# A change to a kernel

A Trainium2 kernel in raw Bass. Each change is traced through the code before it is run; then its result is given, and at the end why.

## The inputs

The reference program's inputs, by name, type and shape:

~~~text
x: float32 [3125, 256]
src: int32 [50000]
dst: int32 [50000]
L0_gnn_W: float32 [256, 256]
L0_gnn_att_src: float32 [8, 32]
L0_gnn_att_dst: float32 [8, 32]
L0_gnn_bias: float32 [256]
L0_gnn_gamma: float32 [256]
L0_gnn_beta: float32 [256]
L0_ffn_router_w: float32 [8, 256]
L0_ffn_w1: float32 [8, 682, 256]
L0_ffn_w2: float32 [8, 256, 682]
L0_ffn_w3: float32 [8, 682, 256]
L1_gnn_W: float32 [256, 256]
L1_gnn_b: float32 [256]
L1_ffn_W_fx: float32 [256, 512]
L1_ffn_b_fx: float32 [512]
L1_ffn_W_x: float32 [256, 512]
L1_ffn_b_x: float32 [512]
L1_ffn_W_slice: float32 [64, 64]
L1_ffn_b_slice: float32 [64]
L1_ffn_W_q: float32 [64, 64]
L1_ffn_W_k: float32 [64, 64]
L1_ffn_W_v: float32 [64, 64]
L1_ffn_W_out: float32 [512, 256]
L1_ffn_b_out: float32 [256]
L1_ffn_temperature: float32 [1, 8, 1, 1]
~~~

## The kernel

This version passes the check below. Parts that the changes do not touch are left out, as marked.

~~~python
from contextlib import ExitStack
import numpy as np
import concourse.bass as bass
from concourse import mybir
F32 = mybir.dt.float32
F32R = mybir.dt.float32r
I32 = mybir.dt.int32
U32 = mybir.dt.uint32
ALU = mybir.AluOpType
ACT = mybir.ActivationFunctionType
AX = mybir.AxisListType.X
N, C, E = 3125, 256, 50000
P, NT = 125, 25
TB = 5
H, D = 8, 32
EP = 128
ET = 392
SB = 14
NB = ET // SB
Q, J = 98, 4
XW = C + H
RW = C + 2 * H
NO_ROW = ET * EP
NO_CHAIN = ET
BIG = 3e38
EPS = 1e-5
class Steps:
    def __init__(self, sem):
        self.sem, self.n, self.turn = sem, 0, None
# ... lines 30 to 33 left out
    def loop(self, turn, k):
        self.turn, self.k, self.first = turn, k, self.n
    def end(self, turns):
        assert self.n - self.first == self.k, (self.n - self.first, self.k)
        self.n, self.turn = self.first + self.k * turns, None
class Kernel:
    def __init__(self, nc, ctx, out, arrays):
        self.nc, self.ctx, self.out, self.a = nc, ctx, out, arrays
        self.opened = None
        self.steps = {e: Steps(self.sem(f"{e}_steps")) for e in ("pe", "act", "dve", "pool")}
    def sb(self, name, shape, dt=F32, ctx=None):
        return (ctx or self.ctx).enter_context(self.nc.sbuf_tensor(name, shape, dt))
    def sem(self, name):
        s = self.nc.semaphore(name)
        if self.opened is None:
            return self.ctx.enter_context(s)
        self.opened.append(self.layer.enter_context(s))
        return self.opened[-1]
# ... lines 52 to 64 left out
        return self.nc.dram_tensor(name, shape, dt, kind=SCRATCH).ap()
SCRATCH = "Internal"
def setup(k):
# ... lines 68 to 73 stand in the diff
    k.rstd = k.sb("rstd", [P, NT])
    k.node = k.sb("node", [P, NT])
    k.deg = k.sb("deg", [P, NT])
    k.main_rows = k.sb("main_row", [128, NT], I32)
    k.chain_rows = k.sb("chain_row", [128, NT], I32)
    k.main_row, k.chain_row = k.main_rows[0:P, :], k.chain_rows[0:P, :]
    k.start_row = k.sb("start_row", [P, NT], I32)
    k.src_e = k.sb("src_e", [EP, ET], I32)
    k.dstq = k.sb("dstq", [Q, J * EP])
# ... lines 83 to 88 stand in the diff
    k.xh_tab = k.dram("xh_tab", [N, XW])
    k.adst_tab = k.dram("adst_tab", [N, H])
    k.adst_edge = k.dram("adst_edge", [ET * EP, H])
    k.gate = k.sb("gate", [P, 2, NT])
    k.places = k.sb("place", [128, 2, NT], I32)
# ... lines 94 to 97 left out
    k.dst_pad = k.dram("dst_pad", [ET * EP])
    k.start_tab = k.dram("start_tab", [N + 1])
    k.parts = k.dram("parts", [ET * EP + 1, RW])
    k.chains = k.dram("chains", [ET + 1, RW])
def tile_of(a, t):
    return a[:, bass.ds(t, 1), :].rearrange("p a c -> p (a c)")
def first_phase(k):
    nc, st = k.nc, k.steps
    ctx = ExitStack()
    with ctx:
        sb = lambda n, s, d=F32: k.sb(n, s, d, ctx)
# ... lines 109 to 114 stand in the diff
        before = sb("before", [P, NT])
        tile = sb("tile", [P, NT])
        tiles_i = sb("tile_i", [128, NT], I32)
# ... lines 118 to 120 left out
        start, end, last = sb("start", [P, NT]), sb("end", [P, NT]), sb("last", [P, NT])
        last_i, has, t0, t1 = sb("last_i", [P, NT], I32), sb("has", [P, NT]), sb("t0", [P, NT]), sb("t1", [P, NT])
# ... lines 123 to 125 left out
        w = sb("w", [128, 2, RW])
        att = sb("att", [128, 2, C])
        prod = sb("prod", [128, 2, C])
# ... lines 129 to 135 stand in the diff
        w_ready = k.sem("w_ready")
        xn_made, xt_turned, xt_made = k.sem("p_xn_made"), k.sem("p_xt_turned"), k.sem("p_xt_made")
# ... lines 138 to 142 left out
        consts = k.sem("consts")
        edges_f = k.sem("edges_f")
        pad_out = k.sem("pad_out")
        turned = k.sem("turned")
# ... lines 147 to 156 left out
        def _(sp):
            sp.wait_ge(padded, 2)
            for a, t in ((k.a["dst"], dstq_i), (k.a["src"], srcq_i)):
                sp.dma_start(t[0:full, :], a[0:full * J * EP].rearrange("(q e) -> q e", e=J * EP)).then_inc(edges_in, 16)
                sp.dma_start(t[full:full + 1, 0:rest], a[full * J * EP:E].rearrange("(q e) -> q e", q=1)).then_inc(edges_in, 16)
            sp.wait_ge(zeroed, 1)
# ... lines 163 to 165 left out
            sp.dma_start(k.dst_pad.rearrange("(q e) -> q e", q=Q), dstq[:, :]).then_inc(pad_out, 16)
            sp.wait_ge(starts_found, 1)
            sp.dma_start(k.start_tab[0:N].rearrange("(t p) -> t p", p=P), start_t[:, :]).then_inc(starts_out, 16)
            sp.dma_start(k.start_tab[N:N + 1].rearrange("(a b) -> a b", a=1), total[:, :]).then_inc(starts_out, 16)
            sp.wait_ge(starts_out, 32)
            sp.dma_start(end_t[:, :], k.start_tab[1:N + 1].rearrange("(t p) -> t p", p=P)).then_inc(ends_in, 16)
            sp.wait_ge(cleared, 16 * H)
            sp.wait_ge(out_done, 32)
        @block.scalar
        def _(act):
            act.dma_start(w[:, :, 0:C], k.a["L0_gnn_W"].rearrange("(a p) c -> p a c", p=128)).then_inc(w_in, 16)
            for i, name in enumerate(("L0_gnn_att_src", "L0_gnn_att_dst")):
                act.dma_start(att[:, i, :], k.a[name].rearrange("(a h) d -> a (h d)", a=1).to_broadcast([128, C])).then_inc(att_in, 16)
# ... lines 179 to 181 left out
            for i in range(NT // TB):
                for s in range(TB):
                    act.wait_ge(xt_turned, i * TB + s + 1 + TB)
                    act.wait_ge(projected, i * TB + s + 1)
                    nc.scalar.copy(xt[:, s, :, :].rearrange("p a n -> p (a n)"), k.ps[s % 3][:, 0:2 * P]).then_inc(xt_made, 1)
            act.wait_ge(taken, NT + TB)
            act.dma_start(k.xh_tab.rearrange("(t p) c -> p t c", p=P), k.xh[:, :, 0:XW]).then_inc(out_done, 16)
            act.dma_start(k.adst_tab.rearrange("(t p) c -> p t c", p=P), k.xh[:, :, XW:RW]).then_inc(out_done, 16)
        @block.gpsimd
        def _(pool):
            me = st["pool"]
# ... lines 193 to 199 stand in the diff
            nc.gpsimd.affine_select(out=k.ident[:, :], in_=k.ident[:, :], compare_op=ALU.not_equal, fill=1.0, base=0,
                                    pattern=[[-1, 128]], channel_multiplier=1)
            nc.gpsimd.iota(k.node[:, :], pattern=[[P, NT]], base=0, channel_multiplier=1,
                           allow_small_or_imprecise_dtypes=True).then_inc(consts, 1)
            pool.wait_ge(tiles_found, 1)
            pool.wait_ge(pad_out, 16)
            for t in range(NT):
                pool.indirect_dma_start(out=windows[:, t, :], out_offset=None, in_=k.dst_pad.rearrange("(a b) -> a b", b=EP),
                                        in_offset=bass.IndirectOffsetOnAxis(ap=tiles_i[:, t:t + 1], axis=0)).then_inc(windows_in, 16)
        @block.tensor
# ... lines 210 to 222 stand in the diff
            pe.wait_ge(w_ready, 1)
            pe.wait_ge(banks_read, 1)
# ... lines 225 to 239 left out
            nc.tensor.transpose(k.ps[0][0:NT, 0:P], start[:, :], k.ident[0:P, 0:P]).then_inc(starts_turned, 1)
            pe.wait_ge(ends_in, 16)
            nc.tensor.transpose(k.ps[1][0:P, 0:NT], end_t[:, :], k.ident[0:NT, 0:NT]).then_inc(ends_turned, 1)
        @block.vector
        def _(dve):
# ... lines 245 to 247 left out
            v.tensor_copy(dstq[:, :], dstq_i[:, :]).then_inc(edges_f, 1)
            dve.wait_ge(edges_f, 1)
            v.tensor_copy(srcq[:, :], srcq_i[:, :]).then_inc(edges_f, 1)
# ... lines 251 to 266 stand in the diff
            me(dve, v.tensor_tensor(k.joins[:, 1:ET], last_b[:, 1:ET], last_b[:, 0:ET - 1], ALU.is_equal))
            dve.wait_ge(consts, 1)
            for t in range(NT):
                v.tensor_scalar(trash[:, t, :], first_b[0:P, :], k.node[:, t:t + 1], None, ALU.is_lt, ALU.add, accum_out=before[:, t:t + 1])
            me(dve, v.memset(total[:, :], float(E)))
# ... lines 272 to 289 left out
            def take_body(i):
                for s in range(TB):
                    dve.wait_ge(projected, i * TB + s + 1 + TB)
                    v.tensor_scalar(tile_of(k.xh, i * TB + s), k.ps[3 + s][0:P, 0:RW], 1.0, None, ALU.mult).then_inc(taken, 1)
# ... lines 294 to 332 left out
    v, me = k.nc.vector, k.steps["dve"]
# ... lines 334 to 347 left out
def spread_phase(k):
    nc, st = k.nc, k.steps
    ctx = ExitStack()
    with ctx:
        sb = lambda n, s, d=F32: k.sb(n, s, d, ctx)
# ... lines 353 to 357 left out
        spread, turned, taken = k.sem("spread"), k.sem("s_turned"), k.sem("s_taken")
# ... lines 359 to 365 left out
        def _(pool):
# ... lines 367 to 369 left out
            for j in range(J):
                pool.indirect_dma_start(out=firsts[:, j, :], out_offset=None, in_=k.adst_tab,
                                        in_offset=bass.IndirectOffsetOnAxis(ap=k.tile_dst[:, j:j + 1], axis=0)).then_inc(firsts_in, 16)
            for t in range(SB):
                pool.indirect_dma_start(out=k.slots[0][0][:, t, :], out_offset=None, in_=k.xh_tab,
                                        in_offset=bass.IndirectOffsetOnAxis(ap=k.src_e[:, t:t + 1], axis=0)).then_inc(k.slots[0][1], 16)
        @block.tensor
        def _(pe):
            pe.wait_ge(spread, H)
            for h in range(H):
# ... lines 380 to 383 left out
                m.then_inc(turned, 1)
        @block.scalar
        def _(act):
            for h in range(H):
                act.wait_ge(turned, h + 1)
                nc.scalar.copy(k.adst_e[:, :, h].rearrange("p (q j) -> p j q", j=J), k.ps[h % 4][:, 0:ET].rearrange("p (j q) -> p j q", j=J)).then_inc(taken, 1)
        @block.vector
        def _(dve):
            v = nc.vector
            dve.wait_ge(sparse_in, 16)
            dve.wait_ge(firsts_in, 16 * J)
            st["dve"](dve, v.tensor_copy(sparse[:, :].rearrange("q (j m) -> q j m", j=J)[:, :, 0:H], firsts[:, :, :]))
            for h in range(H):
                v.tensor_tensor_scan(filled[:, h::H], k.cont_q[:, :], sparse[:, h::H], 0.0, ALU.mult, ALU.add).then_inc(spread, 1)
# ... lines 398 to 525 stand in the diff
                                         start=True, stop=True).then_inc(sums, 1)
        @block.scalar
        def _(act):
            act.sem_inc(taken, BK)
            act.sem_inc(weights_made, 1)
# ... lines 531 to 544 stand in the diff
IP = 2
PAIRS = ET // IP
ITEMS = PAIRS + NT - 1
IB = 7
ITURNS = -(-ITEMS // IB)
ISLOTS = ITURNS * IB
# ... lines 551 to 553 left out
RING = 8
GPAIRS = GB // IP
LAND = 4
class Walk:
    def __init__(self, k, ctx):
# ... lines 559 to 565 stand in the diff
    def scratch(self, ctx):
        sb = lambda n, s, d=F32: self.k.sb(f"walk_{n}", s, d, ctx)
        self.bound, self.pair_row, self.item_row = sb("bound", [NT - 1, 1]), sb("pair_row", [128, PAIRS]), sb("item_row", [128, ISLOTS])
        self.item_col, self.pair_col = sb("item_col", [IHALF, 2]), sb("pair_col", [Q, 2])
# ... lines 570 to 572 left out
        self.pick, self.pair_i = sb("pick", [Q, 2, ISLOTS]), sb("pair_i", [1, ISLOTS], I32)
    def on_pool(self, pool):
        g = self.k.nc.gpsimd
        iota = lambda out, pattern, base, by: g.iota(out, pattern=pattern, base=base, channel_multiplier=by, allow_small_or_imprecise_dtypes=True)
        iota(self.bound[:, :], [[0, 1]], P, P)
# ... lines 578 to 585 stand in the diff
        pe.wait_ge(self.reached, 1)
        t_.matmul(k.ps[1][:, 0:PAIRS], k.ones[0:NT - 1, :], self.past[:, :], start=True, stop=True).then_inc(self.summed, 1)
# ... lines 588 to 590 left out
        m.then_inc(self.spread, 1)
# ... lines 592 to 597 left out
    def on_vector(self, dve):
        k, v, me = self.k, self.k.nc.vector, self.k.steps["dve"]
        dve.wait_ge(self.consts, 1)
        dve.wait_ge(self.lasts, 1)
        v.tensor_scalar(self.past[:, :], k.ps[0][0:NT - 1, IP - 1:ET:IP], self.bound[:, 0:1], None, ALU.is_ge).then_inc(self.reached, 1)
# ... lines 603 to 629 left out
def sum_phase(k):
    nc, st = k.nc, k.steps
    ctx = ExitStack()
    w = k.walk
    with ctx:
        sb = lambda n, s, d=F32: k.sb(f"sum_{n}", s, d, ctx)
        sem = lambda n: k.sem(f"sum_{n}")
        rows = sb("rows", [EP, RING * GPAIRS, IP, C])
        hot = [sb(f"hot{s}", [EP, IB, IP, P]) for s in range(2)]
        rows_in = [k.gather_sem(f"sum_rows_in{s}") for s in range(RING)]
        landed, hot_made, sums, added, lanes = (sem(n) for n in ("landed", "hot_made", "sums", "added", "lanes"))
        lane = k.ps[IB][:, 0:P]
# ... lines 642 to 648 left out
        def _(pool):
            for b in range(GBATCHES):
                if b >= RING:
                    pool.wait_ge(sums, GPAIRS * (b - RING) + GPAIRS - 1 + NT)
                for t in range(GB):
                    at = b * GB + t
                    pool.indirect_dma_start(out=rows[:, at // IP % (RING * GPAIRS), at % IP, :], out_offset=None, in_=k.xn_tab,
                                            in_offset=bass.IndirectOffsetOnAxis(ap=k.src_e[:, at:at + 1], axis=0)).then_inc(rows_in[b % RING], 16)
        @block.tensor
        def _(pe):
            with pe.Fori(0, ITURNS // 2) as i:
                for u in range(2):
                    g = i * 2 + u
                    pe.wait_ge(hot_made, g + 1)
                    for s in range(IB):
                        n = g * IB + s
                        if s % LAND == 0:
                            last = n + min(LAND, IB - s) - 1
                            pe.wait_ge(landed, pe.value_load(w.batch[0:1, bass.ds(last, 1)], min_val=1, max_val=GBATCHES))
# ... lines 668 to 672 left out
                        m.then_inc(sums, 1)
        @block.vector
        def _(dve):
# ... lines 676 to 681 left out
            def add(g, u):
                for s in range(IB):
                    n = g * IB + s
                    node = dve.value_load(w.node[0:1, bass.ds(n, 1)], min_val=0, max_val=NT - 1)
                    dve.wait_ge(sums, n + 1)
# ... lines 687 to 693 stand in the diff
                mark(i * 2 + 1, 1)
                add(i * 2, 0)
# ... lines 696 to 699 left out
            add(ITURNS - 1, 1)
def gather_rows(pool, into, table, row, rows_in):
# ... lines 702 to 751 stand in the diff
            pe.wait_ge(lasts_in, 16)
            for c in range(2):
# ... lines 754 to 785 stand in the diff
            def lay(dst, bank, parts):
                me(dve, v.tensor_copy(dst[:, :].rearrange("p (q j) -> p j q", j=J), k.ps[bank][0:parts, 0:ET].rearrange("p (j q) -> p j q", j=J)))
# ... lines 788 to 821 stand in the diff
    ctx = ExitStack()
    BODIES = NT // TB
    with ctx:
        sb = lambda n, s, d=F32: k.sb(f"gn_{n}", s, d, ctx)
        sem = lambda n: k.sem(f"gn_{n}")
        main = k.mains
        chains = sb("chain", [128, NT, RW])
# ... lines 829 to 836 left out
        vecs_in, gaps, weights, weights_made, own_made, joined, summed, centred, squared, dev, root = (
            sem(n) for n in ("vecs_in", "gaps", "weights", "weights_made", "own_made", "joined", "summed", "centred", "squared", "dev", "root"))
# ... lines 839 to 841 left out
        def _(sp):
            for i, name in enumerate(("L0_gnn_bias", "L0_gnn_gamma", "L0_gnn_beta")):
                sp.dma_start(rowv[:, i, :], k.a[name].rearrange("(a c) -> a c", a=1).to_broadcast([P, C])).then_inc(vecs_in, 16)
# ... lines 845 to 929 left out
        self.made, self.turned, self.kept, self.multiplied, self.taken = (
            k.sem(f"{name}_{n}") for n in ("made", "turned", "kept", "multiplied", "taken"))
# ... lines 932 to 952 left out
    def on_vector(self, dve, fill, take, after=None):
# ... lines 954 to 975 left out
NE, HID = 8, 682
M = 128
NI = (2 * N + NE * (M - 1)) // M
# ... lines 979 to 981 left out
    nc, st = k.nc, k.steps
    ctx = ExitStack()
    with ctx:
        sb = lambda n, s, d=F32: k.sb(f"r_{n}", s, d, ctx)
        sem = lambda n: k.sem(f"r_{n}")
# ... lines 987 to 992 left out
        expert, item, lane = sb("expert", [P, NE]), sb("item", [P, NI]), sb("lane", [P, M])
# ... lines 994 to 997 left out
        before = sb("before", [P, P])
# ... lines 999 to 1128 left out
    ctx = ExitStack()
# ... lines 1130 to 1132 left out
        sb = lambda n, s, d=F32: k.sb(f"w{a}_{n}", s, d, ctx)
        sem = lambda n: k.sem(f"w{a}_{n}")
        raw = [[sb(f"raw{m}{s}", [128, 3, C] if m < 2 else [128, 2, HH]) for s in range(2)] for m in range(3)]
        come = [[sem(f"come{m}{s}") for s in range(2)] for m in range(3)]
        turned, high_made, low_made = sem("turned"), sem("high_made"), sem("low_made")
# ... lines 1138 to 1187 left out
def experts_phase(k, a):
    nc = k.nc
    ctx = ExitStack()
    HH = HB[a + 1] - HB[a]
    BLOCKS = [(b, min(128, HH - 128 * b)) for b in range(-(-HH // 128))]
    X = 4
    with ctx:
        sb = lambda n, s, d=F32: k.sb(f"e{a}_{n}", s, d, ctx)
        sem = lambda n: k.sem(f"e{a}_{n}")
        ix = [sb(f"ix{s}", [M, 1], I32) for s in range(X)]
# ... lines 1198 to 1206 left out
        ix_made, issuing, x_turned, x_high, x_kept = (sem(n) for n in ("ix_made", "issuing", "x_turned", "x_high", "x_kept"))
# ... lines 1208 to 1227 left out
            def load(i, s):
                sp.dma_start(y[s][:, :], rows[bass.ds(i, 1), :, :].rearrange("a p c -> (a p) c")).then_inc(y_in[s], 16)
            def store(i, s, turn):
                sp.wait_ge(y_kept, i + 3)
                sp.dma_start(rows[bass.ds(i, 1), :, :].rearrange("a p c -> (a p) c"), y[s][:, :]).then_inc(y_out[s], 16)
                sp.wait_ge(y_out[s], 16 * turn + 16)
# ... lines 1234 to 1412 left out
    nc, st = k.nc, k.steps
    ctx = ExitStack()
    GROUPS = NT // TB
    with ctx:
        sb = lambda n, s, d=F32: k.sb(f"c_{n}", s, d, ctx)
        sem = lambda n: k.sem(f"c_{n}")
# ... lines 1419 to 1479 left out
HD = 64
# ... lines 1481 to 1483 left out
    nc, st = k.nc, k.steps
    ctx = ExitStack()
    with ctx:
        sb = lambda n, s, d=F32: k.sb(f"n_{n}", s, d, ctx)
        sem = lambda n: k.sem(f"n_{n}")
# ... lines 1489 to 1581 left out
def attention_phase(k):
    nc, st = k.nc, k.steps
    ctx = ExitStack()
    with ctx:
        sb = lambda n, s, d=F32: k.sb(f"t_{n}", s, d, ctx)
        sem = lambda n: k.sem(f"t_{n}")
# ... lines 1588 to 1591 left out
        logit = sb("logit", [P, TB, H, HD])
# ... lines 1593 to 1601 left out
        made, turned, kept, logits, biased, peaked, less, exped, summed, weighed, w_turned, w_kept, added = (
            sem(n) for n in ("made", "turned", "kept", "logits", "biased", "peaked", "less", "exped", "summed", "weighed", "w_turned", "w_kept", "added"))
        mid, mid_pe, mid_act = sem("mid"), sem("mid_pe"), sem("mid_act")
        result, joined, stored = sem("result"), sem("joined"), sem("stored")
        block = ctx.enter_context(nc.Block())
        T, L, X, U = k.ps[0], (k.ps[1], k.ps[2]), k.ps[3], k.ps[4:8]
# ... lines 1608 to 1754 left out
        def _(dve):
# ... lines 1756 to 1806 left out
            for d in range(2):
                rows = slice(64 * d, 64 * d + 64)
# ... lines 1809 to 1815 left out
            for d in range(2):
                rows = slice(64 * d, 64 * d + 64)
# ... lines 1818 to 1831 left out
def build(nc, out, **arrays):
    ctx = ExitStack()
    with ctx:
# ... lines 1835 to 1837 left out
        with ExitStack() as gat:
            k.adst_e = k.sb("adst_e", [EP, ET, H], F32, gat)
            k.slots = rows_slots(k, "gat", XW, range(1), gat)
            with ExitStack() as projecting:
                k.xh = k.sb("xh", [P, NT, RW], F32, projecting)
# ... lines 1843 to 1854 stand in the diff
        router_phase(k)
        with ExitStack() as moe:
# ... lines 1857 to 1893 left out
~~~

## The check

Each version is built for the chip and then run in the instruction-level simulator with its race detector on. The run must end, and the outputs must be finite and agree with the reference within bounds. A version can fail by a data race, a semaphore race, a deadlock, NaN or inf, wrong values, a read of memory that it has not written, or a refusal by the build. The simulator fills memory that was never written with NaN and refuses most reads of bytes that still belong to an earlier tile.

## Change 1, to the kernel above

~~~diff
--- before.py
+++ after.py
@@ -68,6 +68,7 @@
     k.ps = [k.ctx.enter_context(k.nc.psum_tensor(f"bank{i}", [128, 512], F32)) for i in range(8)]
     k.ident = k.sb("ident", [128, 128])
     k.ones = k.sb("ones", [128, 128])
+    k.lane = k.sb("lane", [128, EP])
     k.res = k.sb("res", [P, NT, C])
     k.stats = k.sb("stats", [P, NT, 6])
     k.mv = k.sb("mv", [P, NT, 2])
@@ -83,6 +84,7 @@
     k.dst_e = k.sb("dst_e", [EP, ET])
     k.fwd_e = k.sb("fwd_e", [EP, ET])
     k.bwd_e = k.sb("bwd_e", [EP, ET])
+    k.seat_e = k.sb("seat_e", [EP, ET])
     k.joins = k.sb("joins", [128, ET])
     k.cont_q = k.sb("cont_q", [Q, J * EP])
     k.tile_dst = k.sb("tile_dst", [Q, J], I32)
@@ -109,6 +111,7 @@
         srcq_i, dstq_i = sb("srcq_i", [Q, J * EP], I32), sb("dstq_i", [Q, J * EP], I32)
         srcq, dstq = sb("srcq", [Q, J * EP]), k.dstq
         same = sb("same", [Q, J * EP + 1])
+        seat, seat0, minus = sb("seat", [Q, J * EP]), sb("seat0", [Q, J * EP]), sb("minus", [Q, J * EP])
         first_b = sb("first_b", [128, ET])
         last_b = sb("last_b", [128, ET])
         trash = sb("trash", [P, NT, ET])
@@ -129,7 +132,7 @@
         xn = sb("xn", [P, TB, C])
         xt = sb("xt", [128, TB, 2, P])
         zeros = sb("zeros", [Q, J * EP])
-        zeroed, cleared = k.sem("zeroed"), k.sem("cleared")
+        zeroed, cleared, placed = k.sem("zeroed"), k.sem("cleared"), k.sem("placed")
         mark = sb("mark", [1, 1])
         w_in, att_in = k.sem("w_in"), k.sem("att_in")
         deviations, roots = k.sem("p_deviations"), k.sem("p_roots")
@@ -193,7 +196,9 @@
             nc.gpsimd.memset(srcq_i[:, :], 0).then_inc(padded, 1)
             nc.gpsimd.memset(dstq_i[:, :], N).then_inc(padded, 1)
             nc.gpsimd.memset(zeros[:, :], 0.0).then_inc(zeroed, 1)
+            nc.gpsimd.iota(minus[:, :], pattern=[[0, J], [-1, EP]], base=0, channel_multiplier=0, allow_small_or_imprecise_dtypes=True).then_inc(placed, 1)
             nc.gpsimd.memset(k.ones[:, :], 1.0)
+            nc.gpsimd.iota(k.lane[:, :], pattern=[[1, EP]], base=0, channel_multiplier=0, allow_small_or_imprecise_dtypes=True)
             for rows in (tiles_i[:, :], k.main_rows[:, :], k.chain_rows[:, :], k.places[:, :, :]):
                 nc.gpsimd.memset(rows, 0)
             me(pool, nc.gpsimd.memset(k.ident[:, :], 0.0))
@@ -210,13 +215,13 @@
         def _(pe):
             pe.wait_ge(edges_f, 4)
             pe.wait_ge(consts, 1)
-            for b, t in enumerate((dstq, srcq, same, same)):
+            for b, t in enumerate((dstq, srcq, same, same, seat)):
                 for j in range(J):
                     at = j * EP + (b == 3)
                     last_mm = nc.tensor.transpose(k.ps[b][:, j * Q:(j + 1) * Q], t[:, at:at + EP], k.ident[0:Q, 0:Q])
                 last_mm.then_inc(turned, 1)
             pe.wait_ge(ends_b, 1)
-            nc.tensor.matmul(k.ps[4][:, 0:ET], k.ident[:, 0:1].to_broadcast([128, 128]), k.dst_e[:, :], start=True, stop=True).then_inc(turned, 1)
+            nc.tensor.matmul(k.ps[6][:, 0:ET], k.ident[:, 0:1].to_broadcast([128, 128]), k.dst_e[:, :], start=True, stop=True).then_inc(turned, 1)
             nc.tensor.matmul(k.ps[5][:, 0:ET], k.ident[:, EP - 1:EP].to_broadcast([128, 128]), k.dst_e[:, :], start=True, stop=True).then_inc(turned, 1)
             pe.sem_inc(xt_turned, TB)
             pe.sem_inc(projected, TB)
@@ -251,16 +256,19 @@
             me(dve, v.tensor_tensor(same[:, 1:J * EP], dstq[:, 1:J * EP], dstq[:, 0:J * EP - 1], ALU.is_equal))
             me(dve, v.memset(same[:, 0:J * EP + 1:EP], 0.0))
             v.tensor_copy(k.cont_q[:, :], same[:, 0:J * EP])
-            me(dve, v.tensor_scalar(k.tile_dst[:, :], dstq[:, 0:J * EP:EP], float(N - 1), None, ALU.min))
+            v.tensor_scalar(k.tile_dst[:, :], dstq[:, 0:J * EP:EP], float(N - 1), None, ALU.min)
+            dve.wait_ge(placed, 1)
+            me(dve, v.scalar_tensor_tensor(out=seat0[:, :], in0=same[:, 1:J * EP + 1], scalar=-1.0, in1=minus[:, :], op0=ALU.add, op1=ALU.mult))
+            me(dve, v.tensor_tensor_scan(seat[:, ::-1], same[:, 1:J * EP + 1][:, ::-1], seat0[:, ::-1], 0.0, ALU.mult, ALU.add))
             v.tensor_scalar(same[:, :], same[:, :], -1.0, BIG, ALU.add, ALU.mult).then_inc(edges_f, 2)
-            for b, t in enumerate((k.dst_e, k.src_e, k.fwd_e, k.bwd_e)):
+            for b, t in enumerate((k.dst_e, k.src_e, k.fwd_e, k.bwd_e, k.seat_e)):
                 dve.wait_ge(turned, b + 1)
                 me(dve, v.tensor_copy(t[:, :].rearrange("p (q j) -> p j q", j=J),
                                       k.ps[b][:, 0:ET].rearrange("p (j q) -> p j q", j=J)))
                 if b == 0:
                     dve.sem_inc(ends_b, 1)
-            dve.wait_ge(turned, 6)
-            v.tensor_copy(first_b[:, :], k.ps[4][:, 0:ET])
+            dve.wait_ge(turned, 7)
+            v.tensor_copy(first_b[:, :], k.ps[6][:, 0:ET])
             me(dve, v.tensor_copy(last_b[:, :], k.ps[5][:, 0:ET]))
             dve.sem_inc(banks_read, 1)
             me(dve, v.memset(k.joins[:, 0:1], 0.0))
@@ -398,128 +406,99 @@
 R = 4
 def rows_slots(k, name, width, slots, ctx):
     return [(k.sb(f"{name}_rows{s}", [EP, SB, width], F32, ctx), k.gather_sem(f"{name}_rows_in{s}")) for s in slots]
-def edge_phase(k, name, table, weighted, here):
+def edge_phase(k):
     nc, st = k.nc, k.steps
     ctx = ExitStack()
-    sums_w = C + H if weighted else C
-    out_w = RW if weighted else C
+    sums_w = C + H
     BK = 7
     rows, rows_in = zip(*k.slots)
     with ctx:
-        sb = lambda n, s, d=F32: k.sb(f"{name}_{n}", s, d, ctx)
-        sem = lambda n: k.sem(f"{name}_{n}")
-        ix = [sb(f"ix{s}", [EP, SB], I32) for s in range(R)]
-        dstb = [sb(f"dstb{s}", [EP, SB * EP]) for s in range(2)]
+        sb = lambda n, s, d=F32: k.sb(f"gat_{n}", s, d, ctx)
+        sem = lambda n: k.sem(f"gat_{n}")
         same = [sb(f"same{s}", [EP, SB, EP]) for s in range(2)]
-        outs = [sb(f"outs{s}", [EP, SB, out_w]) for s in range(2)]
-        if weighted:
-            logit0, logit, shifted = (sb(n, [EP, SB, H]) for n in ("logit0", "logit", "shifted"))
-            mask8 = sb("mask8", [EP, 2, SB, H])
-            masks = sb("masks", [SB * H, 2 * EP])
-            running, maxima = sb("running", [SB * H, EP]), sb("maxima", [SB * H, EP])
-        outs_free = sem("outs_free")
-        ix_made, issuing = sem("ix_made"), sem("issuing")
-        dstb_in = [sem(f"dstb_in{s}") for s in range(2)]
-        outs_out = [sem(f"outs_out{s}") for s in range(2)]
-        same_made, logits_made, logits_turned, masks_in = sem("same_made"), sem("logits_made"), sem("logits_turned"), sem("masks_in")
+        outs = [sb(f"outs{s}", [EP, SB, RW]) for s in range(2)]
+        logit0, logit, shifted = (sb(n, [EP, SB, H]) for n in ("logit0", "logit", "shifted"))
+        mask8 = sb("mask8", [EP, 2, SB, H])
+        masks = sb("masks", [SB * H, 2 * EP])
+        maxima = sb("maxima", [SB * H, EP])
+        outs_free, lanes, outs_out = sem("outs_free"), sem("lanes"), [sem(f"outs_out{s}") for s in range(2)]
+        same_made, mask_made, masks_turned, masks_in = sem("same_made"), sem("mask_made"), sem("masks_turned"), sem("masks_in")
+        logits_made, logits_turned = sem("logits_made"), sem("logits_turned")
         maxima_made, maxima_turned, maxima_in, less_max = sem("maxima_made"), sem("maxima_turned"), sem("maxima_in"), sem("less_max")
         weights_made, messages, sums, taken = sem("weights_made"), sem("messages"), sem("sums"), sem("taken")
         block = ctx.enter_context(nc.Block())
+        turned_logit, turned_mask = k.ps[0][0:SB * H, 0:EP], k.ps[0][0:SB * H, 0:2 * EP]
+        running, weight = k.ps[0][0:SB * H, EP:2 * EP], k.ps[0][:, EP:EP + SB * H]
+        turned_max, lane = k.ps[0][:, 2 * EP:2 * EP + SB * H], k.ps[0][:, 3 * EP:4 * EP]
         @block.sync
         def _(sp):
-            out_rows = k.parts[0:ET * EP, 0:out_w].rearrange("(b t e) c -> e b t c", t=SB, e=EP)
-            dst_rows = k.dst_pad.rearrange("(b e) -> b e", b=NB)
+            out_rows = k.parts[0:ET * EP, :].rearrange("(b t e) c -> b e t c", t=SB, e=EP)
             sp.sem_inc(outs_free, 2)
-            def load(b, s, guarded=True):
-                if guarded:
-                    sp.wait_ge(same_made, b)
-                sp.dma_start(dstb[s][:, :], dst_rows[bass.ds(b, 1), :].to_broadcast([EP, SB * EP])).then_inc(dstb_in[s], 16)
-            def store(b, s, turn):
+            for b in range(NB):
+                s = b % 2
                 sp.wait_ge(taken, b * SB + SB + BK)
-                if weighted:
-                    sp.wait_ge(maxima_in, b + 1)
-                sp.dma_start(out_rows[:, bass.ds(b, 1), :, :].rearrange("e b t c -> e (b t) c"), outs[s][:, :, :]).then_inc(outs_out[s], 16)
-                sp.wait_ge(outs_out[s], 16 * turn + 16)
+                sp.wait_ge(maxima_in, b + 1)
+                sp.dma_start(out_rows[b], outs[s][:, :, :]).then_inc(outs_out[s], 16)
+                sp.wait_ge(outs_out[s], 16 * (b // 2) + 16)
                 sp.sem_inc(outs_free, 1)
-            load(0, 0, guarded=False)
-            with sp.Fori(0, NB // 2 - 1) as i:
-                load(i * 2 + 1, 1)
-                store(i * 2, 0, i)
-                load(i * 2 + 2, 0)
-                store(i * 2 + 1, 1, i)
-            load(NB - 1, 1)
-            store(NB - 2, 0, NB // 2 - 1)
-            store(NB - 1, 1, NB // 2 - 1)
         @block.gpsimd
         def _(pool):
-            def gather(b, s):
-                pool.wait_ge(sums, b * SB + SB)
-                nc.gpsimd.tensor_copy(ix[s][:, :], k.src_e[:, bass.ds(b * SB, SB)]).then_inc(ix_made, 1)
-                pool.wait_ge(ix_made, b + 1 - here)
-                pool.sem_inc(issuing, 1)
+            for b in range(1, NB):
+                if b >= R:
+                    pool.wait_ge(sums, (b - R) * SB + SB)
                 for t in range(SB):
-                    pool.indirect_dma_start(out=rows[s][:, t, :], out_offset=None, in_=table,
-                                            in_offset=bass.IndirectOffsetOnAxis(ap=ix[s][:, t:t + 1], axis=0)).then_inc(rows_in[s], 16)
-            for s in range(here, R):
-                gather(s, s)
-            with pool.Fori(1, NB // R) as i:
-                for s in range(R):
-                    gather(i * R + s, s)
+                    pool.indirect_dma_start(out=rows[b % R][:, t, :], out_offset=None, in_=k.xh_tab,
+                                            in_offset=bass.IndirectOffsetOnAxis(ap=k.src_e[:, b * SB + t:b * SB + t + 1], axis=0)).then_inc(rows_in[b % R], 16)
         @block.vector
         def _(dve):
             v, me = nc.vector, st["dve"]
-            dve.sem_inc(same_made, 1)
+            me(dve, v.tensor_copy(lane, k.lane[:, :]))
             with dve.Fori(0, NB // R) as i:
-                if weighted:
-                    me.loop(i, 2 * R)
+                me.loop(i, R)
                 for s in range(R):
                     b = i * R + s
-                    dve.wait_ge(dstb_in[s % 2], 16 * (R // 2) * i + 16 * (s // 2) + 16)
                     dve.wait_ge(sums, b * SB + SB * (R - 1))
-                    v.tensor_tensor(same[s % 2][:, :, :], dstb[s % 2][:, :].rearrange("p (t e) -> p t e", t=SB),
-                                    k.dst_e[:, bass.ds(b * SB, SB)].rearrange("p (t a) -> p t a", a=1).to_broadcast([EP, SB, EP]),
+                    v.tensor_tensor(same[s % 2][:, :, :], lane.rearrange("p (t e) -> p t e", t=1).to_broadcast([EP, SB, EP]),
+                                    k.seat_e[:, bass.ds(b * SB, SB)].rearrange("p (t a) -> p t a", a=1).to_broadcast([EP, SB, EP]),
                                     ALU.is_equal).then_inc(same_made, 1)
-                    if not weighted:
-                        continue
                     for m, mask in enumerate((k.fwd_e, k.bwd_e)):
-                        v.tensor_scalar(mask8[:, m, :, :], mask[:, bass.ds(b * SB, SB)].rearrange("p (t a) -> p t a", a=1).to_broadcast([EP, SB, H]),
-                                        1.0, None, ALU.mult)
+                        last = v.tensor_scalar(mask8[:, m, :, :], mask[:, bass.ds(b * SB, SB)].rearrange("p (t a) -> p t a", a=1).to_broadcast([EP, SB, H]),
+                                               1.0, None, ALU.mult)
+                    last.then_inc(mask_made, 1)
                     dve.wait_ge(rows_in[s], 16 * SB * i + 16 * SB)
                     me(dve, v.tensor_tensor(logit0[:, :, :], rows[s][:, :, C:C + H], k.adst_e[:, bass.ds(b * SB, SB), :], ALU.add))
                     v.scalar_tensor_tensor(out=logit[:, :, :], in0=logit0[:, :, :], scalar=0.2, in1=logit0[:, :, :], op0=ALU.mult, op1=ALU.max).then_inc(logits_made, 1)
-                    dve.wait_ge(masks_in, b + 1)
-                    me(dve, v.tensor_tensor_scan(running[:, :], masks[:, 0:EP], k.ps[0][0:SB * H, 0:EP], -BIG, ALU.add, ALU.max))
+                    dve.wait_ge(logits_turned, b + 1)
+                    v.tensor_tensor_scan(running, masks[:, 0:EP], turned_logit, -BIG, ALU.add, ALU.max).then_inc(lanes, 1)
+                    dve.wait_ge(lanes, b + 1)
                     v.tensor_tensor_scan(maxima[:, ::-1], masks[:, EP:2 * EP][:, ::-1], running[:, ::-1], -BIG, ALU.add, ALU.max).then_inc(maxima_made, 1)
                     dve.wait_ge(maxima_in, b + 1)
-                    v.tensor_tensor(shifted[:, :, :], logit[:, :, :], outs[s % 2][:, :, C + H:RW], ALU.subtract).then_inc(less_max, 1)
+                    v.tensor_tensor(shifted[:, :, :], logit[:, :, :], turned_max.rearrange("p (t h) -> p t h", h=H), ALU.subtract).then_inc(less_max, 1)
                     dve.wait_ge(weights_made, b + 2)
                     for half in range(2):
                         t0, t1 = half * SB // 2, (half + 1) * SB // 2
                         f = rows[s][:, t0:t1, 0:C].rearrange("p t (h d) -> p t h d", h=H)
-                        v.tensor_tensor(f, f, rows[s][:, t0:t1, C:C + H].rearrange("p t (h a) -> p t h a", a=1).to_broadcast([EP, SB // 2, H, D]),
+                        v.tensor_tensor(f, f, weight[:, t0 * H:t1 * H].rearrange("p (t h a) -> p t h a", h=H, a=1).to_broadcast([EP, SB // 2, H, D]),
                                         ALU.mult).then_inc(messages, 1)
-                if weighted:
-                    me.end(NB // R)
+                me.end(NB // R)
         @block.tensor
         def _(pe):
             pe.sem_inc(sums, R * SB)
             with pe.Fori(0, NB // R) as i:
                 for s in range(R):
                     b = i * R + s
-                    if weighted:
-                        pe.wait_ge(logits_made, b + 1)
-                        pe.wait_ge(weights_made, b + 1)
-                        nc.tensor.transpose(k.ps[0][0:SB * H, 0:EP], logit[:, :, :].rearrange("p t h -> p (t h)"), k.ident[:, :])
-                        for m in range(2):
-                            mm = nc.tensor.transpose(k.ps[0][0:SB * H, EP * (m + 1):EP * (m + 2)], mask8[:, m, :, :].rearrange("p t h -> p (t h)"), k.ident[:, :])
-                        mm.then_inc(logits_turned, 1)
-                        pe.wait_ge(maxima_made, b + 1)
-                        nc.tensor.transpose(k.ps[0][:, 384:384 + SB * H], maxima[:, :], k.ident[0:SB * H, 0:SB * H]).then_inc(maxima_turned, 1)
-                    pe.wait_ge(same_made, b + 2)
-                    if not weighted:
-                        pe.wait_ge(rows_in[s], 16 * SB * i + 16 * SB)
+                    pe.wait_ge(mask_made, b + 1)
+                    for m in range(2):
+                        mm = nc.tensor.transpose(turned_mask[:, EP * m:EP * (m + 1)], mask8[:, m, :, :].rearrange("p t h -> p (t h)"), k.ident[:, :])
+                    mm.then_inc(masks_turned, 1)
+                    pe.wait_ge(masks_in, b + 1)
+                    pe.wait_ge(logits_made, b + 1)
+                    nc.tensor.transpose(turned_logit, logit[:, :, :].rearrange("p t h -> p (t h)"), k.ident[:, :]).then_inc(logits_turned, 1)
+                    pe.wait_ge(maxima_made, b + 1)
+                    nc.tensor.transpose(turned_max, maxima[:, :], k.ident[0:SB * H, 0:SB * H]).then_inc(maxima_turned, 1)
+                    pe.wait_ge(same_made, b + 1)
                     for t in range(SB):
-                        if weighted and t % (SB // 2) == 0:
+                        if t % (SB // 2) == 0:
                             pe.wait_ge(messages, 2 * b + 1 + 2 * t // SB)
                         pe.wait_ge(taken, b * SB + t + 1)
                         nc.tensor.matmul(k.ps[1 + t % BK][:, 0:sums_w], same[s % 2][:, t, :], rows[s][:, t, 0:sums_w],
@@ -531,14 +510,14 @@
             with act.Fori(0, NB // R) as i:
                 for s in range(R):
                     b = i * R + s
+                    act.wait_ge(masks_turned, b + 1)
+                    nc.scalar.copy(masks[:, :], turned_mask).then_inc(masks_in, 1)
                     act.wait_ge(outs_free, b + 1)
-                    if weighted:
-                        act.wait_ge(logits_turned, b + 1)
-                        nc.scalar.copy(masks[:, :], k.ps[0][0:SB * H, EP:3 * EP]).then_inc(masks_in, 1)
-                        act.wait_ge(maxima_turned, b + 1)
-                        nc.scalar.copy(outs[s % 2][:, :, C + H:RW], k.ps[0][:, 384:384 + SB * H].rearrange("p (t h) -> p t h", h=H)).then_inc(maxima_in, 1)
-                        act.wait_ge(less_max, b + 1)
-                        nc.scalar.activation(rows[s][:, :, C:C + H], shifted[:, :, :], ACT.Exp).then_inc(weights_made, 1)
+                    act.wait_ge(maxima_turned, b + 1)
+                    nc.scalar.copy(outs[s % 2][:, :, C + H:RW], turned_max.rearrange("p (t h) -> p t h", h=H)).then_inc(maxima_in, 1)
+                    act.wait_ge(less_max, b + 1)
+                    nc.scalar.activation(rows[s][:, :, C:C + H], shifted[:, :, :], ACT.Exp)
+                    nc.scalar.activation(weight, shifted[:, :, :].rearrange("p t h -> p (t h)"), ACT.Exp).then_inc(weights_made, 1)
                     for t in range(SB):
                         act.wait_ge(sums, b * SB + t + 1 + R * SB)
                         nc.scalar.copy(outs[s % 2][:, t, 0:sums_w], k.ps[1 + t % BK][:, 0:sums_w]).then_inc(taken, 1)
@@ -559,7 +538,7 @@
         self.k = k
         sb = lambda n, s, d=F32: k.sb(f"walk_{n}", s, d, ctx)
         sem = lambda n: k.sem(f"walk_{n}")
-        self.lane, self.local = sb("lane", [128, P]), sb("local", [128, ISLOTS, IP])
+        self.local = sb("local", [128, ISLOTS, IP])
         self.slot, self.node, self.batch = sb("slot", [1, ISLOTS], I32), sb("node", [1, ISLOTS], I32), sb("batch", [1, ISLOTS], I32)
         self.consts, self.lasts, self.reached, self.summed, self.found, self.spread, self.picked, self.laid = (
             sem(n) for n in ("consts", "lasts", "reached", "summed", "found", "spread", "picked", "laid"))
@@ -578,8 +557,7 @@
         iota(self.pair_row[:, :], [[1, PAIRS]], 0, 0)
         iota(self.item_row[:, :], [[1, ISLOTS]], 0, 0)
         iota(self.item_col[:, :], [[IHALF, 2]], 0, 1)
-        iota(self.pair_col[:, :], [[1, 2]], 0, 2)
-        iota(self.lane[:, :], [[1, P]], 0, 0).then_inc(self.consts, 1)
+        iota(self.pair_col[:, :], [[1, 2]], 0, 2).then_inc(self.consts, 1)
     def on_tensor(self, pe):
         k, t_ = self.k, self.k.nc.tensor
         t_.matmul(k.ps[0][:, 0:ET], k.ident[:, EP - 1:EP].to_broadcast([128, 128]), k.dst_e[:, :], start=True, stop=True).then_inc(self.lasts, 1)
@@ -687,7 +665,7 @@
                     dve.wait_ge(added, n + IB - 1)
                     into = tile_of(k.sums[(u * IB + s) % 2], node)
                     v.tensor_tensor(into, into, k.ps[s][0:P, 0:C], ALU.add).then_inc(added, 1)
-            v.tensor_copy(lane, w.lane[:, :]).then_inc(lanes, 1)
+            v.tensor_copy(lane, k.lane[:, 0:P]).then_inc(lanes, 1)
             dve.wait_ge(lanes, 1)
             mark(0, 0)
             with dve.Fori(0, ITURNS // 2 - 1) as i:
@@ -702,50 +680,46 @@
     for t in range(NT):
         pool.indirect_dma_start(out=into[:, t, :], out_offset=None, in_=table,
                                 in_offset=bass.IndirectOffsetOnAxis(ap=row[:, t:t + 1], axis=0)).then_inc(rows_in, 16)
-def chain_phase(k, name, weighted):
+def chain_phase(k):
     nc, st = k.nc, k.steps
     ctx = ExitStack()
-    w = RW if weighted else C
+    w = RW
     with ctx:
-        sb = lambda n, s, d=F32: k.sb(f"{name}c_{n}", s, d, ctx)
-        sem = lambda n: k.sem(f"{name}c_{n}")
+        sb = lambda n, s, d=F32: k.sb(f"chain_{n}", s, d, ctx)
+        sem = lambda n: k.sem(f"chain_{n}")
         lasts, carried = sb("lasts", [Q, J, w]), sb("carried", [Q, J, w])
         last_t = [sb(f"last_t{c}", [128, ET]) for c in range(2)]
         sum_t = [sb(f"sum_t{c}", [128, ET]) for c in range(2)]
         dummy = sb("dummy", [1, RW])
-        if weighted:
-            den_t, max_t, den_c, max_c, neg, keep, scale = (sb(n, [H, ET]) for n in ("den_t", "max_t", "den_c", "max_c", "neg", "keep", "scale"))
-            sel = sb("sel", [H, C])
+        den_t, max_t, den_c, max_c, neg, keep, scale = (sb(n, [H, ET]) for n in ("den_t", "max_t", "den_c", "max_c", "neg", "keep", "scale"))
+        sel = sb("sel", [H, C])
         lasts_in, dummies, sel_made, turned = sem("lasts_in"), sem("dummies"), sem("sel_made"), sem("turned")
         dummies_out = sem("dummies_out")
         drops, factors, spread, scanned, back, rows_made, stored = (sem(n) for n in ("drops", "factors", "spread", "scanned", "back", "rows_made", "stored"))
         block = ctx.enter_context(nc.Block())
         @block.sync
         def _(sp):
-            if weighted:
-                sp.wait_ge(dummies, 1)
-                sp.dma_start(k.parts[NO_ROW:NO_ROW + 1, :], dummy[:, :]).then_inc(dummies_out, 16)
-                sp.dma_start(k.chains[NO_CHAIN:NO_CHAIN + 1, :], dummy[:, :]).then_inc(dummies_out, 16)
+            sp.wait_ge(dummies, 1)
+            sp.dma_start(k.parts[NO_ROW:NO_ROW + 1, :], dummy[:, :]).then_inc(dummies_out, 16)
+            sp.dma_start(k.chains[NO_CHAIN:NO_CHAIN + 1, :], dummy[:, :]).then_inc(dummies_out, 16)
             sp.dma_start(lasts[:, :, :], k.parts[0:ET * EP, :].rearrange("(q j e) c -> q j e c", q=Q, j=J)[:, :, EP - 1, 0:w]).then_inc(lasts_in, 16)
-            if weighted:
-                sp.dma_start(k.xh[:, :, 0:XW], k.xh_tab.rearrange("(t p) c -> p t c", p=P)).then_inc(stored, 16)
-                sp.dma_start(k.xh[:, :, XW:RW], k.adst_tab.rearrange("(t p) c -> p t c", p=P)).then_inc(stored, 16)
+            sp.dma_start(k.xh[:, :, 0:XW], k.xh_tab.rearrange("(t p) c -> p t c", p=P)).then_inc(stored, 16)
+            sp.dma_start(k.xh[:, :, XW:RW], k.adst_tab.rearrange("(t p) c -> p t c", p=P)).then_inc(stored, 16)
             sp.wait_ge(rows_made, 1)
             sp.dma_start(k.chains[0:ET, 0:w].rearrange("(q j) c -> q j c", j=J), carried[:, :, :]).then_inc(stored, 16)
-            sp.wait_ge(stored, 48 if weighted else 16)
+            sp.wait_ge(stored, 48)
         @block.gpsimd
         def _(pool):
-            if weighted:
-                me = st["pool"]
-                nc.gpsimd.memset(dummy[:, 0:C + H], 0.0)
-                me(pool, nc.gpsimd.memset(dummy[:, C + H:RW], -BIG))
-                pool.sem_inc(dummies, 1)
-                me(pool, nc.gpsimd.memset(sel[:, :], 1.0))
-                me(pool, nc.gpsimd.affine_select(out=sel[:, :], in_=sel[:, :], compare_op=ALU.is_ge, fill=0.0, base=0,
-                                                 pattern=[[1, C]], channel_multiplier=-D))
-                nc.gpsimd.affine_select(out=sel[:, :], in_=sel[:, :], compare_op=ALU.is_ge, fill=0.0, base=D - 1,
-                                        pattern=[[-1, C]], channel_multiplier=D).then_inc(sel_made, 1)
-                pool.wait_ge(dummies_out, 32)
+            me = st["pool"]
+            nc.gpsimd.memset(dummy[:, 0:C + H], 0.0)
+            me(pool, nc.gpsimd.memset(dummy[:, C + H:RW], -BIG))
+            pool.sem_inc(dummies, 1)
+            me(pool, nc.gpsimd.memset(sel[:, :], 1.0))
+            me(pool, nc.gpsimd.affine_select(out=sel[:, :], in_=sel[:, :], compare_op=ALU.is_ge, fill=0.0, base=0,
+                                             pattern=[[1, C]], channel_multiplier=-D))
+            nc.gpsimd.affine_select(out=sel[:, :], in_=sel[:, :], compare_op=ALU.is_ge, fill=0.0, base=D - 1,
+                                    pattern=[[-1, C]], channel_multiplier=D).then_inc(sel_made, 1)
+            pool.wait_ge(dummies_out, 32)
             gather_rows(pool, k.mains_all, k.parts[:, :], k.main_rows, k.mains_in)
         @block.tensor
         def _(pe):
@@ -754,32 +728,29 @@
                 for j in range(J):
                     m = nc.tensor.transpose(k.ps[c][:, j * Q:(j + 1) * Q], lasts[:, j, c * 128:(c + 1) * 128], k.ident[0:Q, 0:Q])
                 m.then_inc(turned, 1)
-            if weighted:
-                for c in range(2):
-                    for j in range(J):
-                        m = nc.tensor.transpose(k.ps[2 + c][0:H, j * Q:(j + 1) * Q], lasts[:, j, C + c * H:C + (c + 1) * H], k.ident[0:Q, 0:Q])
-                    m.then_inc(turned, 1)
-                pe.wait_ge(sel_made, 1)
-                pe.wait_ge(factors, 3)
-                for c in range(2):
-                    nc.tensor.matmul(k.ps[4 + c][:, 0:ET], sel[:, c * 128:(c + 1) * 128], keep[:, :], start=True, stop=True)
-                    nc.tensor.matmul(k.ps[6 + c][:, 0:ET], sel[:, c * 128:(c + 1) * 128], scale[:, :], start=True, stop=True).then_inc(spread, 1)
-            pe.wait_ge(scanned, 3 if weighted else 2)
+            for c in range(2):
+                for j in range(J):
+                    m = nc.tensor.transpose(k.ps[2 + c][0:H, j * Q:(j + 1) * Q], lasts[:, j, C + c * H:C + (c + 1) * H], k.ident[0:Q, 0:Q])
+                m.then_inc(turned, 1)
+            pe.wait_ge(sel_made, 1)
+            pe.wait_ge(factors, 3)
+            for c in range(2):
+                nc.tensor.matmul(k.ps[4 + c][:, 0:ET], sel[:, c * 128:(c + 1) * 128], keep[:, :], start=True, stop=True)
+                nc.tensor.matmul(k.ps[6 + c][:, 0:ET], sel[:, c * 128:(c + 1) * 128], scale[:, :], start=True, stop=True).then_inc(spread, 1)
+            pe.wait_ge(scanned, 3)
             for c in range(2):
                 for j in range(J):
                     m = nc.tensor.transpose(k.ps[c][0:Q, j * 128:(j + 1) * 128], sum_t[c][:, j:ET:J], k.ident[:, :])
                 m.then_inc(back, 1)
-            if weighted:
-                for c, t in enumerate((den_c, max_c)):
-                    for j in range(J):
-                        m = nc.tensor.transpose(k.ps[2 + c][0:Q, j * H:(j + 1) * H], t[:, j:ET:J], k.ident[0:H, 0:H])
-                    m.then_inc(back, 1)
+            for c, t in enumerate((den_c, max_c)):
+                for j in range(J):
+                    m = nc.tensor.transpose(k.ps[2 + c][0:Q, j * H:(j + 1) * H], t[:, j:ET:J], k.ident[0:H, 0:H])
+                m.then_inc(back, 1)
         @block.scalar
         def _(act):
-            if weighted:
-                act.wait_ge(drops, 1)
-                nc.scalar.activation(keep[:, :], keep[:, :], ACT.Exp).then_inc(factors, 1)
-                nc.scalar.activation(scale[:, :], scale[:, :], ACT.Exp).then_inc(factors, 1)
+            act.wait_ge(drops, 1)
+            nc.scalar.activation(keep[:, :], keep[:, :], ACT.Exp).then_inc(factors, 1)
+            nc.scalar.activation(scale[:, :], scale[:, :], ACT.Exp).then_inc(factors, 1)
         @block.vector
         def _(dve):
             v, me = nc.vector, st["dve"]
@@ -788,34 +759,29 @@
             for c in range(2):
                 dve.wait_ge(turned, c + 1)
                 lay(last_t[c], c, 128)
-            if weighted:
-                dve.wait_ge(turned, 4)
-                lay(den_t, 2, H)
-                lay(max_t, 3, H)
-                me(dve, v.tensor_scalar(neg[:, :], k.joins[0:H, :], -1.0, BIG, ALU.add, ALU.mult))
-                me(dve, v.tensor_tensor_scan(max_c[:, :], neg[:, :], max_t[:, :], -BIG, ALU.add, ALU.max))
-                v.memset(keep[:, 0:1], 0.0)
-                me(dve, v.tensor_tensor(keep[:, 1:ET], max_c[:, 0:ET - 1], max_c[:, 1:ET], ALU.subtract))
-                me(dve, v.tensor_tensor(keep[:, :], keep[:, :], k.joins[0:H, :], ALU.mult))
-                v.tensor_tensor(scale[:, :], max_t[:, :], max_c[:, :], ALU.subtract).then_inc(drops, 1)
-                dve.wait_ge(factors, 2)
-                v.tensor_tensor(keep[:, :], keep[:, :], k.joins[0:H, :], ALU.mult).then_inc(factors, 1)
-                me(dve, v.tensor_tensor(den_t[:, :], den_t[:, :], scale[:, :], ALU.mult))
-                v.tensor_tensor_scan(den_c[:, :], keep[:, :], den_t[:, :], 0.0, ALU.mult, ALU.add).then_inc(scanned, 1)
-                for c in range(2):
-                    dve.wait_ge(spread, c + 1)
-                    me(dve, v.tensor_tensor(last_t[c][:, :], last_t[c][:, :], k.ps[6 + c][:, 0:ET], ALU.mult))
-                    v.tensor_tensor_scan(sum_t[c][:, :], k.ps[4 + c][:, 0:ET], last_t[c][:, :], 0.0, ALU.mult, ALU.add).then_inc(scanned, 1)
-            else:
-                for c in range(2):
-                    v.tensor_tensor_scan(sum_t[c][:, :], k.joins[:, :], last_t[c][:, :], 0.0, ALU.mult, ALU.add).then_inc(scanned, 1)
+            dve.wait_ge(turned, 4)
+            lay(den_t, 2, H)
+            lay(max_t, 3, H)
+            me(dve, v.tensor_scalar(neg[:, :], k.joins[0:H, :], -1.0, BIG, ALU.add, ALU.mult))
+            me(dve, v.tensor_tensor_scan(max_c[:, :], neg[:, :], max_t[:, :], -BIG, ALU.add, ALU.max))
+            v.memset(keep[:, 0:1], 0.0)
+            me(dve, v.tensor_tensor(keep[:, 1:ET], max_c[:, 0:ET - 1], max_c[:, 1:ET], ALU.subtract))
+            me(dve, v.tensor_tensor(keep[:, :], keep[:, :], k.joins[0:H, :], ALU.mult))
+            v.tensor_tensor(scale[:, :], max_t[:, :], max_c[:, :], ALU.subtract).then_inc(drops, 1)
+            dve.wait_ge(factors, 2)
+            v.tensor_tensor(keep[:, :], keep[:, :], k.joins[0:H, :], ALU.mult).then_inc(factors, 1)
+            me(dve, v.tensor_tensor(den_t[:, :], den_t[:, :], scale[:, :], ALU.mult))
+            v.tensor_tensor_scan(den_c[:, :], keep[:, :], den_t[:, :], 0.0, ALU.mult, ALU.add).then_inc(scanned, 1)
+            for c in range(2):
+                dve.wait_ge(spread, c + 1)
+                me(dve, v.tensor_tensor(last_t[c][:, :], last_t[c][:, :], k.ps[6 + c][:, 0:ET], ALU.mult))
+                v.tensor_tensor_scan(sum_t[c][:, :], k.ps[4 + c][:, 0:ET], last_t[c][:, :], 0.0, ALU.mult, ALU.add).then_inc(scanned, 1)
             for c in range(2):
                 dve.wait_ge(back, c + 1)
                 me(dve, v.tensor_copy(carried[:, :, c * 128:(c + 1) * 128], k.ps[c][0:Q, :].rearrange("p (j c) -> p j c", j=J)))
-            if weighted:
-                for c in range(2):
-                    dve.wait_ge(back, c + 3)
-                    me(dve, v.tensor_copy(carried[:, :, C + c * H:C + (c + 1) * H], k.ps[2 + c][0:Q, 0:J * H].rearrange("p (j h) -> p j h", j=J)))
+            for c in range(2):
+                dve.wait_ge(back, c + 3)
+                me(dve, v.tensor_copy(carried[:, :, C + c * H:C + (c + 1) * H], k.ps[2 + c][0:Q, 0:J * H].rearrange("p (j h) -> p j h", j=J)))
             dve.sem_inc(rows_made, 1)
 def gat_node_phase(k):
     nc, st = k.nc, k.steps
@@ -1843,12 +1809,12 @@
                 first_phase(k)
                 spread_phase(k)
             k.slots += rows_slots(k, "gat", XW, range(1, R), gat)
-            edge_phase(k, "gat", k.xh_tab, True, here=1)
+            edge_phase(k)
         with ExitStack() as gat:
             k.xh = k.sb("xh_back", [P, NT, RW], F32, gat)
             k.mains_all, k.mains_in = k.sb("gat_mains", [128, NT, RW], F32, gat), k.gather_sem("gat_mains_in")
             k.mains = k.mains_all[0:P, :, :]
-            chain_phase(k, "gat", True)
+            chain_phase(k)
             gat_node_phase(k)
         k.close_layer()
         k.open_layer()
~~~

### Trace

1. Hunks in order.
- `setup`: adds `k.lane` [128,128] and `k.seat_e` [128,392], 512 + 1568 bytes per partition.
- `first_phase`: adds `seat`, `seat0`, `minus` (2048 bytes each) and semaphore `placed`. Pool gains two iotas. PE transposes a fifth operand into `k.ps[4]` and moves the first-row matmul to `k.ps[6]`. DVE gains an stt, a reversed scan and a fifth copy; its wait on `turned` rises from 6 to 7.
- `edge_phase`: `dstb`, `ix`, `ix_made` and `issuing` go. `running`, `weight`, `turned_max` and `lane` live in bank 0. The sp and pool loops are unrolled, and waits are renumbered.
- `Walk` and `sum_phase`: `self.lane` becomes `k.lane[:, 0:P]`.
- `chain_phase` and `build`: the `weighted` switch is removed.

2. Does `seat` hold the right number? `same[i]` is 1 where edge i has edge i-1's destination. The memset over `0:J * EP + 1:EP` zeroes columns 0, 128, 256, 384, 512. `seat0[i] = (same[i+1] - 1) * minus[i]`, with `minus` = -e: this is e at the last edge of a run and 0 elsewhere. The reversed scan gives seat[511] = 0*0 + 127 = 127; with same[511] = 1, seat[510] = 127. Every edge receives the seat of its run's last edge within its tile. `dve.wait_ge(placed, 1)` orders `minus`. Both tensor inputs of the stt start at partition 0.

3. Does the `(same - 1) * BIG` rewrite overtake the new readers? Both the stt and the scan are wrapped in `me`, and the rewrite follows them. PE starts at `pe.wait_ge(edges_f, 4)`: 1 + 1 + 2, the last two from the rewrite, which is issued after `seat` completed. `seat` is therefore ordered for PE.

4. `turned` count: five transposes give 1 to 5, then two matmuls give 6 and 7. DVE copies wait for 1..5, then 7. PE's matmuls need `ends_b`, given after copy 0, so no cycle forms. Banks 4 and 6 are also projection outputs (`k.ps[3 + s]`), but PE has `pe.wait_ge(banks_read, 1)`, and `banks_read` follows all the bank reads. That closes the bank reuse in the printed lines. The first-phase space total cannot be formed; `edge_phase` itself shrinks through the loss of `dstb` (14336 bytes).

5. What does `same` now compute in `edge_phase`? Column m of tile t is 1 for the edges whose seat is m, so a run's sum lands only at its last edge and the other rows get finite zeros. `chain_phase` reads row EP - 1 of each tile, always a run end. The lines that compute `main_row` are left out; the name `last_i` fits the last edge, but nothing is concluded from that.

6. Bank 0 has three users. For batch 0: DVE reads `lane` for `same`, then makes `mask8` and increments `mask_made` to 1. PE waits for it and writes columns 0..255. ACT waits `masks_turned`, copies, and gives `masks_in`. PE waits `masks_in`, then transposes the logits into 0..127. DVE waits `logits_turned` and scans into 128..255. `lanes` reaches 1 before the second scan reads `running`. PE waits `maxima_made` and writes 256..367. ACT reads these, then DVE reads them after `maxima_in`. ACT writes `weight` after `less_max`, and DVE reads it after `weights_made` reaches 2. PE's next write needs `mask_made` = 2, which DVE issues after the messages. Every hand-over has a wait, so the PSUM collision that the Trainium skill's PSUM page warns of does not arise. `lane` at 384..511 is overwritten by no transpose; `first_mm` clears bits, not data.

7. Operands and counts. Each scan has `masks` in SBUF and one PSUM input, as does `shifted`. fp32 writes into PSUM by DVE and ACT are legal. The loop contains one `me` per s, four per trip, matching `me.loop(i, R)`; the `lane` copy stands before it. `same_made` lost its starting 1 and PE's wait fell from b + 2 to b + 1. `outs_free` starts at 2: batch 2 needs 3, given by store 0. Batch 27 stores at `taken` = 27*14 + 14 + 7 = 399 = 7 + 392. These agree.

8. `same[s % 2]` reuse: DVE waits `sums` ≥ 14b + 42. PE begins with `pe.sem_inc(sums, R * SB)`, so `sums` starts at 56. For b = 2 the wait is 70, meaning 14 real matmuls: batch 0 is finished. This closes, and shows that `sums` carries an offset of 56 here. ACT's `sums` wait, `b * SB + t + 1 + R * SB`, carries the same offset.

9. Does the rewritten gather respect that offset? The old code was `pool.wait_ge(sums, b * SB + SB)`: for b = 4 it is 70, so batch 0's 14 matmuls were required. The new code is `if b >= R: pool.wait_ge(sums, (b - R) * SB + SB)`. For b = 4 it waits 14; for b = 5, 28; b = 6, 42; b = 7, 56. PE's first instruction alone raises `sums` to 56, before any matmul. None of the four waits requires one. A middle trip, b = 14, waits 154, i.e. 98 real matmuls, so batches 0..6 are finished, while slot 2 was last used by batch 10. At b = 27 the wait is 336, i.e. 280 real, covering batches 0..19 while batch 23 owns slot 3. The guard is four batches too weak throughout.

10. What follows at b = 4? The gather writes `rows[0][:, t, :]`. Batch 0 uses the same bytes: DVE reads `rows[0][:, :, C:C + H]` for `logit0`, ACT writes exponentials there, DVE multiplies `rows[0][:, t0:t1, 0:C]` in place, and PE reads them as matmul input. Could another wait order them? Pool's program in this block holds only this `sums` wait; `ix_made` and `issuing` are gone, and `ix_made` ordered only the index copy. Nothing in pool's stream up to the b = 4 gather depends on batch 0's compute.

11. A side effect concerns semaphores. Slot 1's batches 1 and 5 both increment `rows_in[1]`, and the gathers of batch 5 may be in flight with those of batch 1, while DVE waits for 224. The Trainium skill's DMA page says two in-flight DMAs sharing one semaphore can satisfy a wait before the earlier one landed. That is a semaphore race as well. On each offending transfer, however, the write to `rows` precedes its increment, and slot 0 at b = 4 is hit first.

12. `sum_phase` reads `k.lane`, written by Pool in an earlier block. In `chain_phase` the weighted branch is kept line for line: `stored` 48 = three transfers, `factors` 3, `scanned` 3. No fault there.

13. Ranking: the unordered overwrite of live row slots from b = 4 is present on every schedule, because the first four guarded waits are met by the initial 56. The shared `rows_in` counts come second, and damaged values would be only a consequence. The forecast is a data race between the batch 4 gather and batch 0's accesses to `rows[0]`.

Verdict before the run: it fails with a data race (chance of passing: 3 in 100).

### Result

The version failed with a data race.

~~~text
RaceCondition: Single-core race (core 0)
WRITE(gat_rows0) without proper synchronization with prior op READ(gat_rows0) which is PE instruction #161, but this WRITE is only synchronized with PE instructions through #156. The current op is SDMA packets on SWDGE queue 0 (qPoolDynamic) engines 0,1,2,3,4,5,6,7,8,9,10,11,12,13,14,15 (#110 on engine 0).
Prior Instruction I-2580 :  PE Matmult wait:S[gat_taken]>=R[PE_tmp_2577] out=[dt.float32@bank1_set:[[512, 128], [1, 264]]] in=[dt.float32@gat_rows0_set:[[3696, 128], [1, 264]], dt.float32@gat_same0_set:[[1792, 128], [1, 128]]] start_tensor_calc=True stop_tensor_calc=True tile_size=(128, 128) tile_position=(0, 0)  update:S[gat_sums]++1
Current Instruction I-1345 :  PL DMACopy out=[dt.float32@gat_rows0_set:[[3696, 128], [1, 264]]] in=[dt.float32@xh_tab_set:[[264, 3125], [1, 264]], dt.int32@src_e_set+56:[[392, 128], [1, 1]], R[Pool_last_index_1343]] queue=qPoolDynamic mode=Copy oob_is_err=True cce_op=AluOpType.bypass single_packet=False ant_dge_precooked=False  update:S[gat_rows_in0]+=16
~~~

## Trying a fix

Steps 9 and 10 found this. In the message, `src_e_set+56` is the batch 4, tile 0 gather (4 * 14). It writes `gat_rows0` unordered after PE #161, batch 0's matmul; only PE #156 is covered. The wait must include the initial `R * SB`: `b * SB + SB`, 70 here.

~~~diff
--- before.py
+++ after.py
@@ -446,5 +446,5 @@
             for b in range(1, NB):
                 if b >= R:
-                    pool.wait_ge(sums, (b - R) * SB + SB)
+                    pool.wait_ge(sums, b * SB + SB)
                 for t in range(SB):
                     pool.indirect_dma_start(out=rows[b % R][:, t, :], out_offset=None, in_=k.xh_tab,
~~~

At b = 4 the wait becomes 70, so all 14 matmuls of batch 0 are done, and with them DVE's and ACT's uses of the slot. The same wait separates the `rows_in` increments of batches sharing a slot. The last wait, 392, asks for 336 real matmuls, batches 0 to 23, so no cycle forms. A fault behind this one could remain in the bank 0 sharing or in left-out lines, but the printed hand-overs close. Chance of passing: 88 in 100.

The patched version passed the check.

The run confirms that a threshold counting the initial 56 removes the race and that no deadlock follows; the patched version was not run on a chip. This cures the fault. The threshold is the one the old `gather` had, so the rest of the change stays and only gathers issued ahead of a free slot are given up. That PE #161 belongs to batch 0 fits the loop, but the message names no batch.

## Why change 1 failed

A wait for at least a count proves only the work left after the semaphore's head start is subtracted. The rule comes from the code: PE opens with `pe.sem_inc(sums, R * SB)`. Before the change, `pool.wait_ge(sums, b * SB + SB)` in `gather` counted that start. The new threshold, `(b - R) * SB + SB`, did not, although the `sem_inc` stayed.

A chip could be harmed too: the overview page of the Trainium skill calls unsynchronised access by independent engines a real hazard, and a gather may overwrite rows still in use (not run).

The trace in hindsight. The forecast was right, by the true cause. Step 9 decided it, using the offset found in step 8; its counts hold when recounted.

Step 11's second fault, two batches sharing `rows_in[1]`, is absent from the patched version: at b = 5 it waits 84, hence 28 real matmuls, which require batch 1's 224 to have arrived. Steps 3 and 7 rested on the left-out body of `me`. Step 5 left `main_row` open and step 4 left the first-phase space open; the patched version's pass settles both for this check.

To carry over. When the threshold of a semaphore wait is written or changed, look for increments of that semaphore that stand for no work, such as an initial `sem_inc`. Subtract them from the threshold before counting what real work the wait proves.
